# Second layer's first three gathers started before the last node rows are stored, with the missing rows added by one-hot matmuls

A Trainium2 kernel in raw Bass, reviewed for correctness before it was run.

## The reference

~~~python
import numpy as np
import jax
import jax.numpy as jnp
def _softmax(x, axis=-1):
    return jax.nn.softmax(x, axis=axis)
def _gelu(x):
    return jax.nn.gelu(x, approximate=True)
def _silu(x):
    return jax.nn.silu(x)
def _sigmoid(x):
    return jax.nn.sigmoid(x)
def _layernorm(x, axis=-1, eps=1e-05):
    m = jnp.mean(x, axis=axis, keepdims=True)
    v = jnp.var(x, axis=axis, keepdims=True)
    return (x - m) / jnp.sqrt(v + eps)
def _scatter_add(tgt, idx, src, axis=0):
    return tgt.at[idx].add(src)
def _segment_sum(src, seg, n):
    return jax.ops.segment_sum(src, seg, n)
kernel_name = 'mk_gnn_resnorm_d1_gnn_r8_82d4e1'
def setup_inputs(seed: int=0):
    np.random.seed(seed)
    _w = jnp.asarray
    def _rec_inputs():
        import jax
        import jax.numpy as jnp
        _gk = jax.random.key(seed)
        x = -0.000202 + 1 * jax.random.normal(jax.random.fold_in(_gk, 1), (12500, 128), jnp.float32)
        src = jax.random.randint(jax.random.fold_in(_gk, 2), (200000,), 0, 12500, jnp.int32)
        dst = jax.random.randint(jax.random.fold_in(_gk, 3), (200000,), 0, 12500, jnp.int32)
        _o = jnp.argsort(dst, stable=True)
        src = src[_o]
        dst = dst[_o]
        edge_attr_42 = 0.000171677 + 1.0001 * jax.random.normal(jax.random.fold_in(_gk, 11), (200000, 42), jnp.float32)
        edge_weight = jax.random.uniform(jax.random.fold_in(_gk, 13), (200000,), jnp.float32, 0.0, 0.999998)
        node_vec = jax.random.uniform(jax.random.fold_in(_gk, 14), (12500,), jnp.float32, 0.0, 0.999994)
        return (x, src, dst, edge_attr_42, edge_weight, node_vec)
    x, src, dst, edge_attr_42, edge_weight, node_vec = _rec_inputs()
    def _L0_gnn_setup():
        import jax, jax.numpy as jnp
        import numpy as np
        NODE_EMB_DIM = 16
        NUM_REL = 10
        def _rgcn_layer(x, src, dst, edge_type, w_rel, root, bias):
            N = x.shape[0]
            seg = dst * NUM_REL + edge_type
            xs = x[src]
            sums = jax.ops.segment_sum(xs, seg, num_segments=N * NUM_REL)
            cnt = jax.ops.segment_sum(jnp.ones(seg.shape, x.dtype), seg, num_segments=N * NUM_REL)
            mean = (sums / jnp.maximum(cnt, 1.0)[:, None]).reshape(N, NUM_REL, -1)
            return jnp.einsum('nrd,rdo->no', mean, w_rel) + x @ root + bias
        key = jax.random.key(seed)
        ks = jax.random.split(key, 10)
        N, E, C = (6250, 100000, 128)
        s = 1.0 / np.sqrt(C).astype(np.float32)
        x = jax.random.normal(ks[0], (N, C), jnp.float32)
        last_update = jax.random.uniform(ks[1], (N,), jnp.float32)
        t = jax.random.uniform(ks[2], (E,), jnp.float32)
        msg = jax.random.normal(ks[3], (E, 2 * NODE_EMB_DIM + NUM_REL), jnp.float32)
        w_rel1 = jax.random.normal(ks[4], (NUM_REL, C, C), jnp.float32) * s
        root1 = jax.random.normal(ks[5], (C, C), jnp.float32) * s
        b1 = jnp.zeros((C,), jnp.float32)
        w_rel2 = jax.random.normal(ks[6], (NUM_REL, C, C), jnp.float32) * s
        root2 = jax.random.normal(ks[7], (C, C), jnp.float32) * s
        b2 = jnp.zeros((C,), jnp.float32)
        edge_index = jax.random.randint(ks[8], (2, E), 0, N, dtype=jnp.int32)
        return dict(x=x, last_update=last_update, t=t, msg=msg, w_rel1=w_rel1, root1=root1, b1=b1, w_rel2=w_rel2, root2=root2, b2=b2, edge_index=edge_index)
    _L0_gnn_all = _L0_gnn_setup()
    _L0_gnn_in = {k: v for k, v in _L0_gnn_all.items() if k in ('w_rel1', 'root1', 'b1', 'w_rel2', 'root2', 'b2')}
    del _L0_gnn_all
    return {'x': x, 'src': src, 'dst': dst, 'edge_attr_42': edge_attr_42, 'edge_weight': edge_weight, 'node_vec': node_vec, 'L0_gnn_w_rel1': _L0_gnn_in['w_rel1'], 'L0_gnn_root1': _L0_gnn_in['root1'], 'L0_gnn_b1': _L0_gnn_in['b1'], 'L0_gnn_w_rel2': _L0_gnn_in['w_rel2'], 'L0_gnn_root2': _L0_gnn_in['root2'], 'L0_gnn_b2': _L0_gnn_in['b2']}
def reference(x, src, dst, edge_attr_42, edge_weight, node_vec, L0_gnn_w_rel1, L0_gnn_root1, L0_gnn_b1, L0_gnn_w_rel2, L0_gnn_root2, L0_gnn_b2):
    import jax
    import jax.numpy as jnp
    def _L0_gnn_ref(x, last_update, t, msg, w_rel1, root1, b1, w_rel2, root2, b2, edge_index):
        import jax, jax.numpy as jnp
        import numpy as np
        NODE_EMB_DIM = 16
        NUM_REL = 10
        def _rgcn_layer(x, src, dst, edge_type, w_rel, root, bias):
            N = x.shape[0]
            seg = dst * NUM_REL + edge_type
            xs = x[src]
            sums = jax.ops.segment_sum(xs, seg, num_segments=N * NUM_REL)
            cnt = jax.ops.segment_sum(jnp.ones(seg.shape, x.dtype), seg, num_segments=N * NUM_REL)
            mean = (sums / jnp.maximum(cnt, 1.0)[:, None]).reshape(N, NUM_REL, -1)
            return jnp.einsum('nrd,rdo->no', mean, w_rel) + x @ root + bias
        src, dst = (edge_index[0], edge_index[1])
        edge_type = jnp.argmax(msg[:, NODE_EMB_DIM:-NODE_EMB_DIM], axis=1).astype(jnp.int32)
        h = jax.nn.relu(_rgcn_layer(x, src, dst, edge_type, w_rel1, root1, b1))
        return _rgcn_layer(h, src, dst, edge_type, w_rel2, root2, b2)
    edge_index = jnp.stack([src, dst])
    x = _layernorm(x + _L0_gnn_ref(x, node_vec, edge_weight, edge_attr_42, L0_gnn_w_rel1, L0_gnn_root1, L0_gnn_b1, L0_gnn_w_rel2, L0_gnn_root2, L0_gnn_b2, edge_index), axis=-1)
    return x
_drawn_inputs = setup_inputs
def setup_inputs(seed=0):
    import zlib
    import numpy as np
    out = dict(_drawn_inputs(seed))
    spreads = {'L0_gnn_b1': (0.0, 0.1), 'L0_gnn_b2': (0.0, 0.386)}
    factors = {}
    for name, (base, spread) in spreads.items():
        noise = np.random.default_rng([zlib.crc32(name.encode()), seed]).standard_normal(out[name].shape)
        drawn = base * np.exp(spread * noise) if base else spread * noise
        out[name] = jnp.asarray(drawn.astype(out[name].dtype))
    for name, factor in factors.items():
        out[name] = (out[name] * factor).astype(out[name].dtype)
    return out
~~~

## The kernel before

This version passed the check below.

Parts that the change does not touch are left out, as marked.

~~~python
import concourse.bass as bass
from concourse import mybir
from contextlib import ExitStack
F32 = mybir.dt.float32
BF16 = mybir.dt.bfloat16
I32 = mybir.dt.int32
U32 = mybir.dt.uint32
ALU = mybir.AluOpType
ACT = mybir.ActivationFunctionType
AX = mybir.AxisListType
N = 12500
E = 200000
C = 128
R = 10
MSG = 42
TYPE0 = 16
P = 128
GT = 8
GE = GT * P
NGROUP = -(-E // GE)
GPAD = 2 * 4
NG = NGROUP + GPAD
W = 96
U = 4
TURNS = NGROUP // U
FARW = 512
NFAR = -(-N // FARW)
NCOL = NFAR * FARW
SPARE = N + 100
NBLOCK = -(-N // P)
NPAIR = NBLOCK // 2
LASTN = N - (NBLOCK - 1) * P
RC = R * C
YCHUNK = [(0, 512), (512, 512), (1024, 256)]
AHEAD = 3
LAG = 2
PADDST = 1.0e6
HALF = [(0, P), (P, NGROUP - P)]
LASTE = E - (NGROUP - 1) * GE
LASTP = LASTE // GT
TE = U * GE
XR = 4
XTURNS = (NBLOCK - XR) // XR
EPS = 1e-5
assert TURNS * U == NGROUP and NPAIR * 2 == NBLOCK and LASTP * GT == LASTE
def general_path(nc, ctx, branch_sems, x, src, dst, edge_attr, w_rel1, root1, b1, w_rel2, root2, b2, out, table1, table2,
# ... lines 47 to 49 left out
    with mem:
        def sb(name, shape, dt=F32):
            return mem.enter_context(nc.sbuf_tensor("g_" + name, shape, dt))
        def sem(name):
            shared = next(free, None)
            return ctx.enter_context(nc.semaphore("g_" + name)) if shared is None else shared
# ... lines 56 to 107 left out
        S = room[:, 0:2 * GT * W].rearrange("p (q j w) -> p q j w", q=2, j=GT)
# ... lines 109 to 113 left out
        ps_look = mem.enter_context(nc.psum_tensor("g_ps_look", [P, 2, 512], F32))
        ps_agg = mem.enter_context(nc.psum_tensor("g_ps_agg", [P, 512], F32))
        ps_cnt = mem.enter_context(nc.psum_tensor("g_ps_cnt", [P, 512], F32))
        ps_y = [mem.enter_context(nc.psum_tensor(f"g_ps_y{k}", [P, 512], F32)) for k in range(3)]
        ps_root = mem.enter_context(nc.psum_tensor("g_ps_root", [P, 512], F32))
# ... lines 119 to 182 left out
        NCONST = 10
# ... lines 184 to 206 left out
        SPANS = [(0, LAG, False), (LAG, TURNS, True)]
        def general_pool(pool):
# ... lines 209 to 221 left out
            for h, (g0, ng) in enumerate(HALF):
# ... lines 223 to 225 left out
                if full < ng:
                    pool.dma_start(dst_i[h][full:ng - 1, :], dst[(g0 + full) * GE:(g0 + ng - 1) * GE]
                                   .rearrange("(g k) -> g k", k=GE)).then_inc(groups_in, 16)
                    pool.dma_start(dst_i[h][ng - 1:ng, 0:LASTE], dst[E - LASTE:E].rearrange("(g k) -> g k", g=1)
                                   ).then_inc(groups_in, 16)
# ... lines 231 to 249 left out
            load_attr(pool, 0, done=first_attr)
            pool.wait_ge(attr_used, 1)
            load_attr(pool, 1, done=first_attr)
            pool.wait_ge(typed, 1)
            save_types(pool, 0, first_saved)
            for l in range(2):
                for stored in y_stored[0] + y_stored[1]:
                    pool.wait_ge(stored, 16 * NPAIR * (l + 1))
                with pool.Fori(0, TURNS) as i:
                    for s in range(U):
                        pool.wait_ge(idx_ready, i * U + (l * (NGROUP + U) + s + 1))
                        pool.sem_inc(held, 1)
                        for j in range(GT):
                            pool.indirect_dma_start(
                                out=rows[:, s, j, :], out_offset=None, in_=tables[l][:, :],
                                in_offset=bass.IndirectOffsetOnAxis(ap=idx_s[:, s, j:j + 1], axis=0)
                            ).then_inc(rows_in[s], 16)
                far = pool.value_load(flag_i[0:1, 1:2], min_val=0, max_val=1)
                with pool.If(far > 0):
# ... lines 269 to 275 left out
        def general_sp(sp):
# ... lines 277 to 304 left out
            def load_types(g, q, freed):
                if freed is not None:
                    sp.wait_ge(look_ready, freed)
                sp.dma_start(typ_oh[:, q, :], type_row[bass.ds(g, 1), :].to_broadcast([R, GE])
                             ).then_inc(typ_in[q], 16)
            def serve_turn(i, types=U, save=True, attr=True, last=False):
                for s in range(types):
                    if s == 2:
# ... lines 313 to 363 left out
        def general_act(act):
# ... lines 365 to 405 left out
            def give_indices(g, s):
                a_.copy(idx_s[:, s, :], tiles(idx_t, g)).then_inc(idx_ready, 1)
            def next_indices(l, i, s):
                act.wait_ge(agg_ready, i * U + (l * NGROUP + s + 1))
# ... lines 410 to 472 left out
        def general_pe(pe):
            t_ = nc.tensor
            def turn_x(w, r, n=P, first=False):
# ... lines 476 to 478 left out
                if not first:
                    pe.wait_ge(xt_done, w * XR + (r - 1))
                t_.transpose(ps_xt[q][:, 0:n], x_in[0:n, r, :], ident[0:n, 0:n]).then_inc(xt_ready, 1)
            def make_block(l, u, q, n, mid=None):
                b = u * 2 + q
# ... lines 484 to 547 left out
            def aggregate(l, i, s):
                pe.wait_ge(S_ready, i * U + (l * NGROUP + s + 1))
                pe.wait_ge(rows_in[s], i * (16 * GT) + (16 * GT * (l * TURNS + 1)))
                pe.wait_ge(agg_done, i * U + (l * NGROUP + s + 1))
                for j in range(GT):
# ... lines 553 to 619 left out
        def general_dve(dve):
# ... lines 621 to 634 left out
            for credited in (pre_done, cnt_done, fin_ready, fin_z, fin_out, *far_v):
                dve.sem_inc(credited, 1)
            v_.memset(dst_i[1][64:HALF[1][1], :], int(PADDST)).then_inc(pad_set, 1)
            v_.memset(dst_e[:, (NGROUP - 1) * GT:NG * GT], int(PADDST)).then_inc(pad_set, 1)
            v_.memset(idx_t[:, (NGROUP - 1) * GT:NG * GT], 0).then_inc(pad_set, 1)
            v_.memset(acc[:, N:NCOL], 0.0).then_inc(pad_set, 1)
# ... lines 641 to 653 left out
            NT = NGROUP * GT
# ... lines 655 to 665 left out
            G_ = NGROUP
# ... lines 667 to 720 left out
            with dve.If(stream < 1):
# ... lines 722 to 733 left out
                with dve.If(far > 0):
                    with dve.Fori(0, NT) as t:
# ... lines 736 to 739 left out
                        with dve.Fori(0, NFAR) as k:
                            dve.wait_ge(far_v[0], t * (NFAR + 1) + k + 2)
                            v_.tensor_scalar(far_hitb, iota_far[:, :], far_d[:, bass.ds(k, 1)], None,
                                             ALU.is_equal).then_inc(far_a[0], 1)
                            dve.wait_ge(far_b[0], t * NFAR + k + 1)
                            win = cnt[0:R, bass.ds(k * FARW, FARW)]
# ... lines 746 to 812 left out
            def far_sums(l):
                v = far_v[2 + l]
                dve.wait_ge(idx_ready, (l + 1) * (NGROUP + U))
                with dve.Fori(0, NT) as t:
                    dve.wait_ge(v, t * (NFAR + 1) + 1)
                    v_.tensor_copy(idx_s[:, 0, 0:1], idx_t[:, bass.ds(t, 1)]).then_inc(far_idx[l], 1)
                    far_windows(t).then_inc(v, 1)
                    with dve.Fori(0, NFAR) as k:
                        dve.wait_ge(v, t * (NFAR + 1) + k + 2)
                        v_.tensor_scalar(far_hit, iota_far[:, :], far_d[:, bass.ds(k, 1)],
                                         c_t[:, bass.ds(t, 1)], ALU.is_equal, ALU.mult).then_inc(far_a[2 + l], 1)
                        dve.wait_ge(far_b[2 + l], t * NFAR + k + 1)
                        win = acc[:, bass.ds(k * FARW, FARW)]
                        v_.tensor_tensor(win, ps_y[0][:, :], win, ALU.add).then_inc(v, 1)
                dve.wait_ge(v, NT * (NFAR + 1) + 1)
            FARSTEPS = 1 + GT * (NFAR + 5)
# ... lines 829 to 916 left out
TILES = -(-E // P)
LAPS = 14
HALVES = 2 * LAPS
OCTS = 7
HT = OCTS * GT
HQ = HT // 4
HN = 448
RN = 2 * HN
TPAD = HALVES * HT
QUADS = TPAD // 4
CHUNKS = -(-TILES // P)
FULLT = E // P
HALFT = E - FULLT * P
NATF = (CHUNKS - 1) * P
START = (0, 5, 12, 19)
WIDE = (13, 16, 18, 20)
WN = 20
TCOL = R * WN
QWIN = START[3] + WIDE[3]
USED = (R + 1) * QWIN
RING = RN + QWIN
HE = HT * P
NH = HN // 4
ENDN = N - (HALVES - 1) * HN
ENDE = E - (HALVES - 1) * HE
ENDP = ENDE // HT
ENDJ = ENDE - ENDP * HT
SHORT = TPAD - TILES
REALQ = -(-TILES // 4)
EARLY = 192
LATE = ENDN - EARLY
PARTS = HALVES + 1
BAND = 32
CROWS = 2 * BAND + R
assert LATE > 0 and LATE % 4 == 0
assert 0 < ENDN <= HN and ENDN % 4 == 0 and TPAD >= TILES and SHORT < GT
PE_ = mybir.EngineType.PE
DVE_ = mybir.EngineType.DVE
IN_RANGE = "the flag that chooses this path is computed from the same rows and bounds them"
def gnn_kernel(nc, x, src, dst, edge_attr, w_rel1, root1, b1, w_rel2, root2, b2, out, table1, table2,
               type_row, row_scratch):
    ctx = ExitStack()
    with ctx:
        def sb(name, shape, dt=F32):
            return ctx.enter_context(nc.sbuf_tensor(name, shape, dt))
        def ps(name, shape=(P, 512)):
            return ctx.enter_context(nc.psum_tensor(name, list(shape), F32))
        def sem(name):
            return ctx.enter_context(nc.semaphore(name))
# ... lines 966 to 1017 left out
        xt_in = sem("xt_in")
        root_done = sem("root_done")
        out_ready = sem("out_ready")
        outT_taken = sem("outT_taken")
        back_turned = sem("back_turned")
        h_ready = sem("h_ready")
        hT_saved = sem("hT_saved")
        rows_saved = sem("rows_saved")
        z_ready = sem("z_ready")
        z_sum = sem("z_sum")
        z_mid = sem("z_mid")
        z_sq = sem("z_sq")
        z_var = sem("z_var")
# ... lines 1031 to 1033 left out
        NCONST = 9
# ... lines 1035 to 1044 left out
        iota_c = sb("iota_c", [P, TCOL + WN])
        rev_r = sb("rev_r", [P, R])
        p4 = sb("p4", [P, 32])
        base4 = sb("base4", [P, P])
        sel = sb("sel", [CROWS, R, P], BF16)
        zero_f = sb("zero_f", [P, 1])
        zero_b = sb("zero_b", [P, USED], BF16)
        eps = sb("eps", [P, 1])
        bias = [sb(f"bias{l}", [P, 1]) for l in range(2)]
        half_row = sb("half_row", [1, QUADS])
        lap_row = sb("lap_row", [1, QUADS])
        low_row = sb("low_row", [1, QUADS])
        high_row = sb("high_row", [1, QUADS])
        nat_s = sb("nat_s", [P, CHUNKS, P])
        nat_d = sb("nat_d", [P, CHUNKS, P + 1])
        nat_r = nat_s
        base_s = sb("base_s", [P, CHUNKS])
# ... lines 1062 to 1081 left out
        S = sb("S", [P, 2, GT, TCOL])
# ... lines 1083 to 1106 left out
        sq_end = spare[0:LATE // 2, 1280:1280 + 2 * C].rearrange("p (c d) -> p c d", c=2)
        rc_f = [z[0:R, :, :].rearrange("p c d -> p (c d)") for z in (z_s, z_end)]
        ps_agg = [ps(f"ps_agg{q}", (P, 2, 512)) for q in range(2)]
        ps_bc = ps("ps_bc", (P, 2, 512))
        ps_out = ps("ps_out")
        ps_iota = ps("ps_iota")
        tp_bank = [ps_agg[q // 2][:, q % 2, :] for q in range(4)]
        late_bc = [ps_bc[:, 0, :], ps_bc[:, 1, :], ps_agg[1][:, 1, :], ps_agg[0][:, 0, :], ps_agg[0][:, 1, :]]
        late_out, late_back = ps_agg[1][:, 0, :], ps_bc[:, 0, :]
        htab = table2[0:N, :]
        hT_d = table1[0:P * 98, :].rearrange("(p a) c -> p (a c)", p=P)
        rc_d = table1[20000:20000 + CROWS * 49, :].rearrange("(p a) c -> p (a c)", p=CROWS)
        typ_d = type_row.rearrange("g e -> (g e)")
        def halves(eng, l, singly=1):
            n = l * HALVES
            for start, end in [(0, 1), (1, LAPS - singly), *((k, k + 1) for k in range(LAPS - singly, LAPS))]:
                if end - start == 1:
                    for b in (2 * start, 2 * start + 1):
# ... lines 1125 to 1137 left out
        def nodes_of(b):
            return ENDN if is_(b, HALVES - 1) else HN
        def part_rows(ap, b, lo, n):
            rows_ = ap[bass.ds(b * HN + lo, n), :]
            return rows_.rearrange("(p c) d -> p c d", c=4) if n == HN else rows_.rearrange("(c p) d -> p c d", c=2)
        def blocks(tile, n):
            return tile[0:n // 4, :, :] if n == HN else tile[0:n // 2, 0:2, :]
        END = HALVES - 1
        EARLY_PART, LATE_PART = (END, 0, EARLY), (END, EARLY, LATE)
# ... lines 1147 to 1151 left out
        def _(pool):
# ... lines 1153 to 1158 left out
            g_.affine_select(out=base4[:].rearrange("p (a c) -> p a c", c=4),
                             in_=base4[:].rearrange("p (a c) -> p a c", c=4), compare_op=ALU.not_equal, fill=1.0,
                             base=0, pattern=[[-4, P // 4], [0, 4]], channel_multiplier=1).then_inc(consts_done, 1)
            for tile, step, mult in ((iota_c, 1, 0), (p4, -4, 1)):
                g_.iota(tile[:], pattern=[[step, tile.shape[1]]], base=0, channel_multiplier=mult,
                        allow_small_or_imprecise_dtypes=True).then_inc(consts_done, 1)
            g_.iota(rev_r[:], pattern=[[-1, R]], base=R, channel_multiplier=0,
                    allow_small_or_imprecise_dtypes=True).then_inc(consts_done, 1)
            for tile, step, count in ((half_row, HN, HALVES), (lap_row, RN, LAPS)):
                g_.iota(tile[:].rearrange("a (l q) -> a l q", l=count), pattern=[[step, count], [0, QUADS // count]],
                        base=0, channel_multiplier=0, allow_small_or_imprecise_dtypes=True).then_inc(consts_done, 1)
            def gather(l, o, j, at):
                pool.indirect_dma_start(
                    out=rows[:, o, j, :], out_offset=None, in_=(x, htab)[l][:, :],
                    in_offset=bass.IndirectOffsetOnAxis(ap=at, axis=0)).then_inc(rows_in[o], 16)
            pool.wait_ge(first_in, 16)
            for j in range(GT):
                gather(0, 0, j, idx_0[:, j:j + 1])
            pool.wait_ge(idx_done, 1)
            for o in range(1, OCTS):
                for j in range(GT):
                    gather(0, o, j, idx_t[:, o * GT + j:o * GT + j + 1])
            pool.wait_ge(flags_done, 1)
            fast = pool.value_load(flag_i[0:1, 0:1], min_val=0, max_val=1)
            with pool.If(fast < 1):
                pool.wait_ge(clean, 1)
                general_pool(pool)
            with pool.If(fast > 0):
                for l in range(2):
                    if l:
                        pool.wait_ge(rows_saved, 16 * PARTS)
                    for b, before, with_it, par, past in halves(pool, l):
                        if l == 0 and is_(b, 0):
                            continue
                        for o in range(OCTS):
                            if o in (0, 4):
                                pool.wait_ge(idx_b if o else idx_a, before)
                                if not isinstance(b, int):
                                    pool.sem_inc(held, 1)
                            pool.wait_ge(agg_ready[o], before)
                            if not isinstance(b, int):
                                pool.sem_inc(held, 1)
                            for j in range(GT - SHORT if is_(b, HALVES - 1) and o == OCTS - 1 else GT):
                                gather(l, o, j, idx_s[:, par, o * GT + j:o * GT + j + 1])
        @blk.sync
        def _(sp):
            def load_natural(ap, nat, done):
                tile = nat[:, :, :].bitcast(I32)
                sp.dma_start(tile[:, 0:CHUNKS - 1, 0:P], ap[0:NATF * P].rearrange("(k p c) -> p k c", p=P, c=P)
                             ).then_inc(done, 16)
# ... lines 1209 to 1222 left out
            def load_x(b, n=HN):
                sp.dma_start(blocks(x_in, n), part_rows(x, b, 0, n)).then_inc(x_in_done, 16)
            def load_x_end():
                sp.dma_start(x_end[:, :, :], part_rows(x, *LATE_PART)).then_inc(x_end_in, 16)
            sp.wait_ge(pad_set, 2)
            load_natural(src, nat_s, src_in)
# ... lines 1229 to 1238 left out
            with sp.If(fast > 0):
# ... lines 1240 to 1247 left out
                    sp.wait_ge(typ_saved, times)
                    hold(b)
                    sp.dma_start(typ_n[:, :], flat.rearrange("(t e) -> t e", e=P)).then_inc(typ_in, 16)
                def save_part(b, lo, n, made, rows_from):
                    sp.wait_ge(h_ready, made)
                    hold(b)
                    sp.dma_start(part_rows(htab, b, lo, n), blocks(rows_from, n)).then_inc(rows_saved, 16)
                    sp.wait_ge(outT_taken, made)
                    hold(b)
                    sp.dma_start(hT_d[:, bass.ds(b * HN + lo, n)], (outT if n == HN else outT_end)[:, lo:lo + n]
                                 ).then_inc(hT_saved, 16)
                def save_counts(b, made):
                    sp.wait_ge(cnt_ready, made)
                    hold(b)
                    sp.dma_start(rc_d[:, bass.ds(b * (HN // 2), nodes_of(b) // 2)],
                                 rc_b[:, 0:nodes_of(b)].bitcast(F32)).then_inc(cnt_saved, 16)
                turn_typ(0, 1, 16)
                for b, before, with_it, par, past in halves(sp, 0, singly=2):
                    last = is_(b, HALVES - 1)
                    if isinstance(b, int):
                        nth, times = with_it + 1, with_it * 16 + 16
                    else:
                        nth, times = sp.snap(with_it + 1), sp.snap(with_it * 16 + 16)
                    if not (isinstance(b, int) and b >= HALVES - 2):
                        sp.wait_ge(attr_used, with_it)
                        hold(b)
                        load_attr(b + 2, par)
# ... lines 1275 to 1277 left out
                    if not is_(b, 0):
                        sp.wait_ge(xt_turned, before)
                        hold(b)
                    load_x(b, EARLY if last else HN)
                    if last:
                        load_x_end()
                    if not is_(b, 0):
                        save_counts(b - 1, before)
                        save_part(b - 1, 0, HN, before, h_s)
                save_part(*EARLY_PART, PARTS - 1, h_early)
                save_part(*LATE_PART, PARTS, z_end)
                save_counts(END, PARTS)
                sp.wait_ge(hT_saved, 16 * PARTS)
                sp.wait_ge(cnt_saved, 16 * HALVES)
                def save_out(b, lo, n, made, rows_from):
                    sp.wait_ge(o_ready, made)
                    hold(b)
                    sp.dma_start(part_rows(out, b, lo, n), blocks(rows_from, n)).then_inc(rows_saved, 16)
                sp.wait_ge(xt_turned, HALVES)
                load_x_end()
                for b, before, with_it, par, past in halves(sp, 1, singly=1):
                    n = nodes_of(b)
                    if not (isinstance(b, int) and b < 2):
                        save_out(b - 2, 0, HN, sp.snap(before - (HALVES + 1)) if not isinstance(b, int) else b - 1, o_s)
                    sp.wait_ge(bc_ready[4], past)
                    hold(b)
                    sp.dma_start(rc_b[:, 0:n].bitcast(F32), rc_d[:, bass.ds(b * (HN // 2), n // 2)]
                                 ).then_inc(cnt_in, 16)
                    sp.wait_ge(root_done, past)
                    hold(b)
                    sp.dma_start(xt_s[:, 0:n], hT_d[:, bass.ds(b * HN, n)]).then_inc(xt_in, 16)
                    if not is_(b, 0):
                        sp.wait_ge(z_ready, sp.snap(before - HALVES) if not isinstance(b, int) else b)
                        hold(b)
                    load_x(b, EARLY if is_(b, END) else HN)
                save_out(END - 1, 0, HN, END, o_s)
                save_out(*EARLY_PART, END + 1, z_s)
                save_out(*LATE_PART, END + 2, z_end)
                sp.wait_ge(rows_saved, 2 * 16 * PARTS)
        @blk.scalar
        def _(act):
# ... lines 1319 to 1350 left out
            with act.If(fast > 0):
                A = 4 * GT
# ... lines 1353 to 1356 left out
                def clear(par, n, made):
                    act.wait_ge(scaled[4], made)
                    lo = par * HN
                    a_.copy(ring[:, :, lo:lo + n], zero_f[:, 0:1].rearrange("p (a u) -> p a u", a=1)
                            .to_broadcast([P, R + 1, n])).then_inc(ring_zeroed, 1)
                def take_xt(b, before, with_it):
                    n = nodes_of(b)
# ... lines 1364 to 1368 left out
                    a_.copy(xt_s[:, 0:n], ps_out[:, 0:n]).then_inc(xt_ready, 1)
                def take_out(l, b, lo, n, prev, made, saved, bank=ps_out):
                    act.wait_ge(out_ready, made)
                    if prev is not None:
                        act.wait_ge(back_turned, prev)
                    if saved is not None:
                        act.wait_ge(hT_saved, saved)
                    if not isinstance(b, int):
                        act.sem_inc(held, 1)
                    a_.activation((outT if n == HN else outT_end)[:, lo:lo + n], bank[:, 0:n],
                                  (ACT.Relu, ACT.Identity)[l], bias=bias[l][:, 0:1]).then_inc(outT_taken, 1)
                def take_rows(b, n, made, saved, to, bank=ps_out):
                    act.wait_ge(back_turned, made)
                    if saved is not None:
                        act.wait_ge(rows_saved, saved)
                    if not isinstance(b, int):
                        act.sem_inc(held, 1)
                    p, c, _ = blocks(to, n).shape
                    a_.copy(blocks(to, n).rearrange("p c d -> p (c d)"), bank[0:p, 0:c * C]).then_inc(h_ready, 1)
                def square(n, made, z=z_s):
                    act.wait_ge(z_mid, made)
                    a_.activation(blocks(sq_s if n == HN else sq_end, n), blocks(z, n), ACT.Square).then_inc(z_sq, 1)
                def root_of_variance(n, made, st=stat):
                    p, c, _ = blocks(z_s, n).shape
                    act.wait_ge(z_var, made)
                    a_.activation(st[0:p, 2, 0:c], st[0:p, 1, 0:c], ACT.Sqrt, bias=eps[0:p, 0:1],
                                  scale=1.0 / C).then_inc(z_std, 1)
                act.wait_ge(bias_in, 32)
                act.wait_ge(small_set, 1)
                give(1, 1, 0)
                act.wait_ge(comb_ready, 1)
# ... lines 1400 to 1465 left out
        def _(pe):
# ... lines 1467 to 1482 left out
            pe.wait_ge(nat_ready, 4)
            t_.transpose(ps_bc[0:1, 0, 0:P], sorted_p[:, 0:1], ident[:, :]).then_inc(row_turned, 1)
            pe.wait_ge(flags_done, 1)
            fast = pe.value_load(flag_i[0:1, 0:1], min_val=0, max_val=1)
# ... lines 1487 to 1489 left out
            with pe.If(fast > 0):
# ... lines 1491 to 1493 left out
                def turn_types(made, times, b=0):
# ... lines 1495 to 1497 left out
                    hold(b)
                    t_.transpose(ps_bc[:, 0, 0:HT], typ_n[:, :], ident[0:HT, 0:HT]).then_inc(typ_turned, 1)
                def aggregate(l, b, par, o, h):
                    bank = ps_agg[(par + o) % 2][:, h, :]
# ... lines 1502 to 1546 left out
                    return [ap[:, c * (n // 2):(c + 1) * (n // 2)] for c in range(2)]
                def turn_x(from_, lo, n):
                    for c, cols in enumerate(columns(ps_out, lo, n)):
                        m = cols.shape[1]
                        ins = t_.transpose(cols, from_[0:m, c, :], ident[0:m, 0:m])
                    return ins
                def transform(l, lo, n, what, made, bank=ps_out):
                    for r in what:
                        if r < 0:
                            t_.matmul(bank[:, 0:n], lhsT=root[l][:, :], rhs=xt_s[:, lo:lo + n], start=True, stop=False
                                      ).then_inc(root_done, 1)
                        else:
                            if r % 2 == 0:
                                pe.wait_ge(scaled[r // 2], made)
                            ins = t_.matmul(bank[:, 0:n], lhsT=wall[l][:, r, :], rhs=mean[:, r, lo:lo + n],
                                            start=False, stop=(r == R - 1))
                            if r == R - 1:
# ... lines 1564 to 1569 left out
                SPREADS = {(1, 0): 0, (1, 1): 1, (2, 0): 2, (2, 1): 3, (3, 0): 4}
                TYPES = {(2, 0): (-1, 0, 1), (2, 1): (2, 3), (3, 0): (4, 5), (3, 1): (6, 7), (4, 0): (8, 9)}
                END_TYPES = {(2, 0): (-1, 0, 1), (2, 1): (2, 3), (3, 0): (4, 5, 6, 7), (3, 1): (8, 9)}
                def first_part(l, past):
                    early = past + 1
                    if l == 0:
# ... lines 1576 to 1578 left out
                        turn_x(x_in, 0, EARLY)
                        turn_x(x_end, EARLY, LATE).then_inc(xt_turned, 1)
                    for k in range(5):
                        spread_part(l, 0, EARLY, k, early, ps_bc[:, k % 2, :],
# ... lines 1583 to 1590 left out
                    transform(l, 0, EARLY, range(2, R), early)
                pe.wait_ge(small_set, 1)
                turn_types(None, 16)
                for l in range(2):
                    pe.wait_ge(weights_in[l], 32)
                    if l:
                        pe.wait_ge(h_ready, PARTS)
                    for b, before, with_it, par, past in halves(pe, l):
                        known = isinstance(b, int)
                        last = is_(b, END)
                        n = l * HALVES
                        landed = with_it * P if known else pe.snap(with_it * P)
                        some = not is_(b, 0)
                        prev = past - 1 if known else pe.snap(past - 1)
# ... lines 1605 to 1610 left out
                            done, times = before, pe.snap(before * 16)
                        for o in range(OCTS):
                            pe.wait_ge(S_ready[o], with_it)
                            if o == OCTS - 1 and (l or last):
                                gone = SHORT * 16 * (l + last)
                                pe.wait_ge(rows_in[o], landed - gone if known else pe.snap(landed - gone))
                            else:
                                pe.wait_ge(rows_in[o], landed)
                            for h in range(quads_of(b, o)):
                                aggregate(l, b, par, o, h)
                                if some and (o, h) in SPREADS:
                                    spread(l, SPREADS[o, h], past, times)
                                types = END_TYPES if last else TYPES
# ... lines 1624 to 1660 left out
        def _(dve):
            v_ = nc.vector
            steps = [0]
            def link(ins):
                steps[0] += 1
                ins.then_inc(own, 1)
                dve.wait_ge(own, steps[0])
            v_.memset(nat_s[:, CHUNKS - 1, :].bitcast(I32), 0).then_inc(pad_set, 1)
            v_.memset(nat_d[:, CHUNKS - 1, :].bitcast(I32), int(PADDST)).then_inc(pad_set, 1)
            v_.memset(first_q[:, :].bitcast(I32), N).then_inc(pad_set, 1)
            v_.memset(zero_f[:, :], 0.0).then_inc(pad_set, 1)
            v_.memset(eps[:, :], EPS)
# ... lines 1673 to 1676 left out
            dve.wait_ge(src_in, 48)
            v_.tensor_copy(nat_s[:, :, :], nat_s[:, :, :].bitcast(I32)).then_inc(nat_ready, 1)
            for q, bank in enumerate(tp_bank):
                n = min(4 * P, TPAD - 4 * P * q)
# ... lines 1681 to 1771 left out
            with dve.If(fast > 0):
                def hold(b):
                    if not isinstance(b, int):
                        dve.sem_inc(held, 1)
                def make_types(par, landed, nth, saved):
                    a = attr[:, par, :, TYPE0:TYPE0 + R]
                    dve.wait_ge(attr_in[par], landed)
                    v_.tensor_reduce(out=amax[:, :], in_=a, op=ALU.max, axis=AX.X).then_inc(attr_max, 1)
                    dve.wait_ge(attr_max, nth)
                    v_.tensor_tensor(ahit[:, :, :], a, bc(amax[:, :], HT, R), ALU.is_equal).then_inc(attr_used, 1)
                    dve.wait_ge(attr_used, nth)
                    v_.tensor_tensor(ahit[:, :, :], ahit[:, :, :], bc1(rev_r[:, :], HT, R), ALU.mult
                                     ).then_inc(attr_rev, 1)
                    dve.wait_ge(attr_rev, nth)
                    if saved is not None:
                        dve.wait_ge(typ_saved, saved)
                    v_.tensor_reduce(out=typ_p[:, :], in_=ahit[:, :, :], op=ALU.max, axis=AX.X).then_inc(typ_ready, 1)
                def take_types(b, par, nth, saved):
                    cols = bass.ds(b * HT, HT)
                    dve.wait_ge(typ_turned, nth)
                    if saved is not None:
                        dve.wait_ge(comb_saved, saved)
                        hold(b)
                    v_.scalar_tensor_tensor(out=comb_b[:, par, :], in0=ps_bc[:, 0, 0:HT], scalar=-float(WN),
# ... lines 1796 to 1798 left out
                    v_.tensor_tensor(hit[:, par, :, :], bc1(ps_iota[:, TCOL:TCOL + WN], HT, WN),
                                     bc(rel_t[:, cols], HT, WN), ALU.is_equal).then_inc(typ_taken, 1)
                def make_S(par, o, used, sl):
                    if used is not None:
# ... lines 1803 to 1821 left out
                def fold(l, l_first, before, with_it):
# ... lines 1823 to 1827 left out
                    dve.wait_ge(fold_done, before)
                def reciprocals(par, lo, n, made, last_made, saved):
                    f0, f1 = (f[:, 0:n] for f in rc_f)
                    if last_made is not None:
                        dve.wait_ge(cnt_ready, last_made)
                        dve.wait_ge(cnt_saved, saved)
                    v_.tensor_scalar(f0, ring[0:R, R, par * HN + lo:par * HN + lo + n], 1.0, None, ALU.max
                                     ).then_inc(rc_step[0], 1)
# ... lines 1836 to 1839 left out
                    dve.wait_ge(rc_step[2], made)
                    v_.tensor_tensor(f0, f1, rc_b[0:R, lo:lo + n], ALU.subtract).then_inc(rc_step[3], 1)
                    dve.wait_ge(rc_step[3], made)
                    v_.tensor_copy(rc_b[BAND:BAND + R, lo:lo + n], f0)
# ... lines 1844 to 1872 left out
                def spread_of(n, nth, st=stat):
# ... lines 1874 to 1876 left out
                    v_.tensor_reduce(out=st[0:p, 1, 0:c], in_=sq, op=ALU.add, axis=AX.X).then_inc(z_var, 1)
                def normalise(b, n, nth, saved, z=z_s, st=stat, to=o_s):
                    z, to = blocks(z, n), blocks(to, n)
                    p, c, _ = z.shape
                    dve.wait_ge(z_std, nth)
                    v_.reciprocal(st[0:p, 3, 0:c], st[0:p, 2, 0:c]).then_inc(z_rstd, 1)
                    dve.wait_ge(z_rstd, nth)
                    if saved is not None:
                        dve.wait_ge(rows_saved, saved)
                    hold(b)
                    v_.tensor_tensor(to, z, st[0:p, 3, 0:c].rearrange("p (c u) -> p c u", u=1)
                                     .to_broadcast([p, c, C]), ALU.mult).then_inc(o_ready, 1)
                dve.wait_ge(ring_clear, 1)
                make_types(0, 16, 1, None)
                take_types(0, 0, 1, None)
                dve.wait_ge(comb_ready, 1)
                make_S(0, 0, None, 0)
                for l in range(2):
                    if l:
                        dve.sem_inc(fold_read, 2)
                        dve.sem_inc(fold_done, 2)
                        dve.wait_ge(rows_saved, 16 * PARTS)
                    for b, before, with_it, par, past in halves(dve, l):
                        known = isinstance(b, int)
                        last = is_(b, HALVES - 1)
                        some = not is_(b, 0)
                        _, pos = nc.values_load_multi_w_load_instructions(
                            pos_i[0:1, bass.ds(b * HQ, HQ)], engines=(DVE_,), min_val=0, max_val=RN - 1,
# ... lines 1905 to 1908 left out
                        for o in range(OCTS):
# ... lines 1910 to 1932 left out
                                dve.wait_ge(ring_zeroed, before)
                            if l == 1 and last and o == 5:
                                normalise(END - 1, HN, END, (end - 2) * 16)
                                centre(END, EARLY, END + 1, END, end, (x_in_done, 2 * HALVES * 16))
                                spread_of(EARLY, END + 1)
                                normalise(END, EARLY, END + 1, None, to=z_s)
                            add_sums(l, b, par, o, pos, before, with_it)
                            if some and o == 0 and l == 0:
                                dve.wait_ge(added[0][1], with_it)
                                reciprocals(1 - par, 0, HN, past, None if is_(b, 1) else prev,
                                            None if is_(b, 1) else (prev * 16 if known else dve.snap(prev * 16)))
                            if some and o in (1, 2):
                                scale(b, 1 - par, 0, HN, 2 * o - 1, None, past)
# ... lines 1946 to 1979 left out
_INS = ['x', 'src', 'dst', 'edge_attr_42', 'L0_gnn_w_rel1', 'L0_gnn_root1', 'L0_gnn_b1',
        'L0_gnn_w_rel2', 'L0_gnn_root2', 'L0_gnn_b2']
def kernel(**inputs):
# ... lines 1983 to 1988 left out
    for name in _INS:
        a = _np.ascontiguousarray(inputs[name])
        arrays[f"in_{name}_dram"] = a
        args.append(nc.dram_tensor(f"in_{name}_dram", a.shape, _mybir.dt.from_np(a.dtype), kind="ExternalInput").ap())
    out = nc.dram_tensor("out_0_dram", (N, C), F32, kind="ExternalOutput").ap()
    table1 = nc.dram_tensor("table1", (N * R, C), F32, kind="Internal").ap()
    table2 = nc.dram_tensor("table2", (N * R, C), F32, kind="Internal").ap()
    type_row = nc.dram_tensor("type_row", (NGROUP, GE), F32, kind="Internal").ap()
    row_scratch = nc.dram_tensor("row_scratch", (2, NGROUP), F32, kind="Internal").ap()
# ... lines 1998 to 2001 left out
~~~

## The change

The first gathers of layer two waited until every row of layer one had been stored. The change keeps a second copy of the hidden table, `h_ahead`, whose last `LATE` = 212 rows are zero, and lets the first `AHEAD` = 3 octs of half 0 gather from it as soon as the early rows are saved. The late rows these octs miss are added afterwards: a one-hot of the source index is multiplied with `z_end` into `ps_bc`, and VectorE adds the result to `rows`. This should hide the last store behind gathers that are already running.

~~~diff
--- before.py
+++ after.py
@@ -944,8 +944,9 @@
 SHORT = TPAD - TILES
 REALQ = -(-TILES // 4)
 EARLY = 192
 LATE = ENDN - EARLY
+AHEAD = 3
 PARTS = HALVES + 1
 BAND = 32
 CROWS = 2 * BAND + R
 assert LATE > 0 and LATE % 4 == 0
@@ -1020,8 +1021,15 @@
         out_ready = sem("out_ready")
         outT_taken = sem("outT_taken")
         back_turned = sem("back_turned")
         h_ready = sem("h_ready")
+        zero_rows = sem("zero_rows")
+        ahead_saved = sem("ahead_saved")
+        late_src = sem("late_src")
+        late_src_read = sem("late_src_read")
+        late_hit = sem("late_hit")
+        late_rows = sem("late_rows")
+        rows_mended = sem("rows_mended")
         hT_saved = sem("hT_saved")
         rows_saved = sem("rows_saved")
         z_ready = sem("z_ready")
         z_sum = sem("z_sum")
@@ -1047,9 +1055,9 @@
         p4 = sb("p4", [P, 32])
         base4 = sb("base4", [P, P])
         sel = sb("sel", [CROWS, R, P], BF16)
         zero_f = sb("zero_f", [P, 1])
-        zero_b = sb("zero_b", [P, USED], BF16)
+        zero_b = sb("zero_b", [P, USED + 1], BF16)
         eps = sb("eps", [P, 1])
         bias = [sb(f"bias{l}", [P, 1]) for l in range(2)]
         half_row = sb("half_row", [1, QUADS])
         lap_row = sb("lap_row", [1, QUADS])
@@ -1112,11 +1120,15 @@
         ps_iota = ps("ps_iota")
         tp_bank = [ps_agg[q // 2][:, q % 2, :] for q in range(4)]
         late_bc = [ps_bc[:, 0, :], ps_bc[:, 1, :], ps_agg[1][:, 1, :], ps_agg[0][:, 0, :], ps_agg[0][:, 1, :]]
         late_out, late_back = ps_agg[1][:, 0, :], ps_bc[:, 0, :]
-        htab = table2[0:N, :]
-        hT_d = table1[0:P * 98, :].rearrange("(p a) c -> p (a c)", p=P)
-        rc_d = table1[20000:20000 + CROWS * 49, :].rearrange("(p a) c -> p (a c)", p=CROWS)
+        htab, h_ahead = table2[0:N, :], table1[0:N, :]
+        hT_d = table2[20000:20000 + P * 98, :].rearrange("(p a) c -> p (a c)", p=P)
+        rc_d = table2[40000:40000 + CROWS * 49, :].rearrange("(p a) c -> p (a c)", p=CROWS)
+        late_hits = [attr[0:LATE // 2, 1, :, :].rearrange("p t m -> p (t m)")[:, 0:2 * GE]
+                     .rearrange("p (c e) -> p c e", c=2)]
+        late_hits = [(late_hits[0][:, 0, :], late_hits[0][:, 1, :]),
+                     tuple(t[0:LATE // 2, :, :].rearrange("p k c -> p (k c)")[:, 0:GE] for t in (nat_s, nat_d))]
         typ_d = type_row.rearrange("g e -> (g e)")
         def halves(eng, l, singly=1):
             n = l * HALVES
             for start, end in [(0, 1), (1, LAPS - singly), *((k, k + 1) for k in range(LAPS - singly, LAPS))]:
@@ -1166,11 +1178,11 @@
                     allow_small_or_imprecise_dtypes=True).then_inc(consts_done, 1)
             for tile, step, count in ((half_row, HN, HALVES), (lap_row, RN, LAPS)):
                 g_.iota(tile[:].rearrange("a (l q) -> a l q", l=count), pattern=[[step, count], [0, QUADS // count]],
                         base=0, channel_multiplier=0, allow_small_or_imprecise_dtypes=True).then_inc(consts_done, 1)
-            def gather(l, o, j, at):
+            def gather(l, o, j, at, table=htab):
                 pool.indirect_dma_start(
-                    out=rows[:, o, j, :], out_offset=None, in_=(x, htab)[l][:, :],
+                    out=rows[:, o, j, :], out_offset=None, in_=(x, table)[l][:, :],
                     in_offset=bass.IndirectOffsetOnAxis(ap=at, axis=0)).then_inc(rows_in[o], 16)
             pool.wait_ge(first_in, 16)
             for j in range(GT):
                 gather(0, 0, j, idx_0[:, j:j + 1])
@@ -1185,22 +1197,26 @@
                 general_pool(pool)
             with pool.If(fast > 0):
                 for l in range(2):
                     if l:
-                        pool.wait_ge(rows_saved, 16 * PARTS)
+                        pool.wait_ge(zero_rows, 16)
+                        pool.wait_ge(ahead_saved, 16 * HALVES)
                     for b, before, with_it, par, past in halves(pool, l):
                         if l == 0 and is_(b, 0):
                             continue
                         for o in range(OCTS):
                             if o in (0, 4):
                                 pool.wait_ge(idx_b if o else idx_a, before)
                                 if not isinstance(b, int):
                                     pool.sem_inc(held, 1)
+                            if l and is_(b, 0) and o == AHEAD:
+                                pool.wait_ge(rows_saved, 16 * PARTS)
                             pool.wait_ge(agg_ready[o], before)
                             if not isinstance(b, int):
                                 pool.sem_inc(held, 1)
                             for j in range(GT - SHORT if is_(b, HALVES - 1) and o == OCTS - 1 else GT):
-                                gather(l, o, j, idx_s[:, par, o * GT + j:o * GT + j + 1])
+                                gather(l, o, j, idx_s[:, par, o * GT + j:o * GT + j + 1],
+                                       h_ahead if is_(b, 0) and o < AHEAD else htab)
         @blk.sync
         def _(sp):
             def load_natural(ap, nat, done):
                 tile = nat[:, :, :].bitcast(I32)
@@ -1250,8 +1266,10 @@
                     sp.dma_start(typ_n[:, :], flat.rearrange("(t e) -> t e", e=P)).then_inc(typ_in, 16)
                 def save_part(b, lo, n, made, rows_from):
                     sp.wait_ge(h_ready, made)
                     hold(b)
+                    if lo == 0:
+                        sp.dma_start(part_rows(h_ahead, b, lo, n), blocks(rows_from, n)).then_inc(ahead_saved, 16)
                     sp.dma_start(part_rows(htab, b, lo, n), blocks(rows_from, n)).then_inc(rows_saved, 16)
                     sp.wait_ge(outT_taken, made)
                     hold(b)
                     sp.dma_start(hT_d[:, bass.ds(b * HN + lo, n)], (outT if n == HN else outT_end)[:, lo:lo + n]
@@ -1260,8 +1278,14 @@
                     sp.wait_ge(cnt_ready, made)
                     hold(b)
                     sp.dma_start(rc_d[:, bass.ds(b * (HN // 2), nodes_of(b) // 2)],
                                  rc_b[:, 0:nodes_of(b)].bitcast(F32)).then_inc(cnt_saved, 16)
+                def load_late_src(o):
+                    sp.dma_start(late_hits[o % 2][0].bitcast(I32), src[o * GE:(o + 1) * GE]
+                                 .rearrange("(a e) -> a e", a=1).to_broadcast([LATE // 2, GE])).then_inc(late_src, 16)
+                sp.wait_ge(small_set, 1)
+                sp.dma_start(h_ahead[N - LATE:N, :].rearrange("r c -> (r c)").rearrange("(p k) -> p k", p=P),
+                             zero_b[:, 0:2 * LATE].bitcast(F32)).then_inc(zero_rows, 16)
                 turn_typ(0, 1, 16)
                 for b, before, with_it, par, past in halves(sp, 0, singly=2):
                     last = is_(b, HALVES - 1)
                     if isinstance(b, int):
@@ -1280,8 +1304,11 @@
                         hold(b)
                     load_x(b, EARLY if last else HN)
                     if last:
                         load_x_end()
+                        sp.wait_ge(attr_used, HALVES)
+                        for o in range(2):
+                            load_late_src(o)
                     if not is_(b, 0):
                         save_counts(b - 1, before)
                         save_part(b - 1, 0, HN, before, h_s)
                 save_part(*EARLY_PART, PARTS - 1, h_early)
@@ -1294,8 +1321,11 @@
                     hold(b)
                     sp.dma_start(part_rows(out, b, lo, n), blocks(rows_from, n)).then_inc(rows_saved, 16)
                 sp.wait_ge(xt_turned, HALVES)
                 load_x_end()
+                for o in range(2, AHEAD):
+                    sp.wait_ge(late_rows, o - 1)
+                    load_late_src(o)
                 for b, before, with_it, par, past in halves(sp, 1, singly=1):
                     n = nodes_of(b)
                     if not (isinstance(b, int) and b < 2):
                         save_out(b - 2, 0, HN, sp.snap(before - (HALVES + 1)) if not isinstance(b, int) else b - 1, o_s)
@@ -1380,8 +1410,11 @@
                 def take_rows(b, n, made, saved, to, bank=ps_out):
                     act.wait_ge(back_turned, made)
                     if saved is not None:
                         act.wait_ge(rows_saved, saved)
+                        if not isinstance(b, int):
+                            act.sem_inc(held, 1)
+                        act.wait_ge(ahead_saved, saved)
                     if not isinstance(b, int):
                         act.sem_inc(held, 1)
                     p, c, _ = blocks(to, n).shape
                     a_.copy(blocks(to, n).rearrange("p c d -> p (c d)"), bank[0:p, 0:c * C]).then_inc(h_ready, 1)
@@ -1549,8 +1582,18 @@
                     for c, cols in enumerate(columns(ps_out, lo, n)):
                         m = cols.shape[1]
                         ins = t_.transpose(cols, from_[0:m, c, :], ident[0:m, 0:m])
                     return ins
+                def rows_of_late(o):
+                    pe.wait_ge(late_hit, o + 1)
+                    if o:
+                        pe.wait_ge(rows_mended, o)
+                    for j in range(GT):
+                        for c, hits in enumerate(late_hits[o % 2]):
+                            ins = t_.matmul(ps_bc[:, j // 4, (j % 4) * C:(j % 4 + 1) * C],
+                                            lhsT=hits[:, j * P:(j + 1) * P], rhs=z_end[:, c, :],
+                                            start=(c == 0), stop=(c == 1))
+                    ins.then_inc(late_rows, 1)
                 def transform(l, lo, n, what, made, bank=ps_out):
                     for r in what:
                         if r < 0:
                             t_.matmul(bank[:, 0:n], lhsT=root[l][:, :], rhs=xt_s[:, lo:lo + n], start=True, stop=False
@@ -1594,8 +1637,9 @@
                 for l in range(2):
                     pe.wait_ge(weights_in[l], 32)
                     if l:
                         pe.wait_ge(h_ready, PARTS)
+                        rows_of_late(0)
                     for b, before, with_it, par, past in halves(pe, l):
                         known = isinstance(b, int)
                         last = is_(b, END)
                         n = l * HALVES
@@ -1613,8 +1657,12 @@
                             pe.wait_ge(S_ready[o], with_it)
                             if o == OCTS - 1 and (l or last):
                                 gone = SHORT * 16 * (l + last)
                                 pe.wait_ge(rows_in[o], landed - gone if known else pe.snap(landed - gone))
+                            elif l and is_(b, 0) and o < AHEAD:
+                                pe.wait_ge(rows_mended, o + 1)
+                                if o + 1 < AHEAD:
+                                    rows_of_late(o + 1)
                             else:
                                 pe.wait_ge(rows_in[o], landed)
                             for h in range(quads_of(b, o)):
                                 aggregate(l, b, par, o, h)
@@ -1885,8 +1933,23 @@
                         dve.wait_ge(rows_saved, saved)
                     hold(b)
                     v_.tensor_tensor(to, z, st[0:p, 3, 0:c].rearrange("p (c u) -> p c u", u=1)
                                      .to_broadcast([p, c, C]), ALU.mult).then_inc(o_ready, 1)
+                def find_late(o):
+                    ids, more = late_hits[o % 2]
+                    dve.wait_ge(late_src, 16 * (o + 1))
+                    for c, hits in ((1, more), (0, ids)):
+                        ins = v_.tensor_scalar(hits, ids.bitcast(I32), p4[0:LATE // 2, 0:1],
+                                               float(N - LATE + c * (LATE // 2)), ALU.subtract, ALU.is_equal)
+                        if c:
+                            ins.then_inc(late_src_read, 1)
+                            dve.wait_ge(late_src_read, o + 1)
+                    ins.then_inc(late_hit, 1)
+                def mend_rows(o):
+                    dve.wait_ge(rows_in[o], (HALVES + 1) * P)
+                    dve.wait_ge(late_rows, o + 1)
+                    have = rows[:, o, :, :].rearrange("p (u j) c -> p u (j c)", u=2)
+                    v_.tensor_tensor(have, ps_bc[:, :, :], have, ALU.add).then_inc(rows_mended, 1)
                 dve.wait_ge(ring_clear, 1)
                 make_types(0, 16, 1, None)
                 take_types(0, 0, 1, None)
                 dve.wait_ge(comb_ready, 1)
@@ -1894,9 +1957,9 @@
                 for l in range(2):
                     if l:
                         dve.sem_inc(fold_read, 2)
                         dve.sem_inc(fold_done, 2)
-                        dve.wait_ge(rows_saved, 16 * PARTS)
+                        mend_rows(0)
                     for b, before, with_it, par, past in halves(dve, l):
                         known = isinstance(b, int)
                         last = is_(b, HALVES - 1)
                         some = not is_(b, 0)
@@ -1935,8 +1998,15 @@
                                 normalise(END - 1, HN, END, (end - 2) * 16)
                                 centre(END, EARLY, END + 1, END, end, (x_in_done, 2 * HALVES * 16))
                                 spread_of(EARLY, END + 1)
                                 normalise(END, EARLY, END + 1, None, to=z_s)
+                            if l == 0 and last and o == 5:
+                                for k in range(2):
+                                    find_late(k)
+                            if l == 1 and is_(b, 0) and o + 1 < AHEAD:
+                                if o + 1 >= 2:
+                                    find_late(o + 1)
+                                mend_rows(o + 1)
                             add_sums(l, b, par, o, pos, before, with_it)
                             if some and o == 0 and l == 0:
                                 dve.wait_ge(added[0][1], with_it)
                                 reciprocals(1 - par, 0, HN, past, None if is_(b, 1) else prev,
~~~

## The check

The check is the build for the chip, then a run in the instruction-level simulator with its race detector on. The run must end, and the outputs must be finite and agree with the reference within bounds. The ways it can end:

A. it passes
B. a data race: two accesses to the same memory (SBUF, PSUM or DRAM) that nothing orders, a PSUM bank conflict among them
C. a semaphore race: a wait that different increments can meet, or an increment or clear that is not ordered with a wait and can change what the wait sees
D. deadlock or hang: instructions wait on each other for ever, whether the build finds the cycle, the simulator stops, or the run times out
E. NaN or inf turns up in an output or on the way
F. wrong values: finite, but they differ from the reference by more than the check allows
G. a read of memory that was never written or still holds another tile's data, or an access out of bounds
H. the build refuses the kernel: no space, an operand or instruction that the hardware rules do not allow, or a check of the builder such as low-precision accumulation
I. the chip stops the program with an error

## The review, before the run

**Tables.** `h_ahead` is `table1[0:N]`. Parts 0..26 and the early part fill rows 0..12287, and the zero DMA fills 12288..12499, which is 128 × 212 fp32. `zero_b[:, 0:2 * LATE]` is 424 bf16 columns, and the width `USED + 1` = 430 makes the bitcast even. `hT_d` (20000..32543) and `rc_d` (40000..43625) now lie in `table2`, clear of `htab`. Pool waits `zero_rows` 16 and `ahead_saved` 16·28. There are 28 calls with `lo == 0`, so the total is exact. From `o == AHEAD` it waits `rows_saved` 16·29. Safe.

**Index layout.** `LATE_PART` uses "(c p)" with c=2, so `z_end[p, c]` is row 12288 + 106c + p. `find_late` tests src − p == 12288 + 106c. Column j·128+p of the one-hot lands on partition p of tile j, as in `rows[:, o, j, :]`. Values stay below 12500, exact in fp32. Safe.

**PSUM.** Each group in `ps_bc` finishes (c=0, c=1) before the next `start` in its bank, so clearing the written bits loses nothing. `h_ready >= PARTS` orders the first write after `late_back` is read. `rows_of_late(o)` waits `rows_mended >= o`. The first `spread` of layer two follows `rows_mended >= 3`. No bank conflict found.

**rows.** `mend_rows` waits `rows_in[o]` ≥ 29·128, the full count for o < 6. PE waits `rows_mended`, and the next gather waits `agg_ready`. Ordered.

**Deadlock.** DVE mends oct 0 before its loop. PE issues `rows_of_late(1)` before aggregating oct 0, and DVE mends oct 1 before `add_sums(0)`. Source block 2 needs `late_rows >= 1`, which PE gives first. SP reaches the first two loads after `xt_turned >= 27` and `attr_used >= 28`; neither should need DVE beyond oct 5 of half 27. No cycle found.

**Buffer reuse.** `attr[:, 1]` is free after the 28th `attr_used`. `nat_s` and `nat_d` look dead after preparation. Overwriting `ids` in place is guarded by `late_src_read`. Block 2 overwrites block 0 only after `late_rows >= 1`. The removed DVE wait on `rows_saved` is replaced by the chain pool → gather 3 → PE → DVE before `z_s` or `z_end` changes.

**`take_rows`.** `ahead_saved` rises with `rows_saved` for parts 0..26, and each next part waits for the previous one, so one store is in flight at each partial wait.

**`late_src`, the least trusted place.** In the last half SP runs `for o in range(2): load_late_src(o)` with no wait between the two. Both DMAs add 16 to the one semaphore `late_src`. DVE then runs `dve.wait_ge(late_src, 16 * (o + 1))`, so `find_late(0)` passes at 16 while up to 32 may come.

The Trainium skill's page "DMA: Bandwidth & Descriptors" says completion is not FIFO per issuing engine. It also says two DMAs in flight on one semaphore can jointly fill a count meant for the first. The value 16 can therefore come from block 1 in `nat_s`, or from parts of both, while block 0 in `attr` is still landing. Nothing else on `late_src` orders block 0 before `find_late(0)` reads it.

The visible rest of the kernel avoids this pattern. `attr_in[par]` and `rows_in[o]` are one semaphore per slot, `weights_in` and `bias_in` are waited at their full totals, and partial waits on stores have one transfer outstanding. The third load is fine, because by then DVE has passed 32. A detector that asks which increments can meet a wait should report the 16. Timing would probably hide it in the values.

**Left open by omitted lines.** The partition count of `z_end` must be 106 to match `hits`, and the old uses of `zero_b` must not take its whole width.

Chances: A 0.30, B 0.08, C 0.46, D 0.04, E 0.01, F 0.03, G 0.02, H 0.06, I 0.00.

Forecast: C

## The result

The version failed with a semaphore race.

~~~text
SemaphoreRace: DVE (I-11021) waits for semaphore $205 late_src >= 16, which can be met by SP (I-3248) (incremented it to 16) and also by SP (I-3249) (incremented it to 32): on hardware the wait may pass after either.
~~~

## The repair

A later version passed the same check. Against the failing version:

~~~diff
--- before.py
+++ after.py
@@ -1930,19 +1930,19 @@
                     v_.reciprocal(st[0:p, 3, 0:c], st[0:p, 2, 0:c]).then_inc(z_rstd, 1)
                     dve.wait_ge(z_rstd, nth)
                     if saved is not None:
                         dve.wait_ge(rows_saved, saved)
                     hold(b)
                     v_.tensor_tensor(to, z, st[0:p, 3, 0:c].rearrange("p (c u) -> p c u", u=1)
                                      .to_broadcast([p, c, C]), ALU.mult).then_inc(o_ready, 1)
                 def find_late(o):
                     ids, more = late_hits[o % 2]
-                    dve.wait_ge(late_src, 16 * (o + 1))
+                    dve.wait_ge(late_src, 16 * max(o + 1, 2))
                     for c, hits in ((1, more), (0, ids)):
                         ins = v_.tensor_scalar(hits, ids.bitcast(I32), p4[0:LATE // 2, 0:1],
                                                float(N - LATE + c * (LATE // 2)), ALU.subtract, ALU.is_equal)
                         if c:
                             ins.then_inc(late_src_read, 1)
                             dve.wait_ge(late_src_read, o + 1)
                     ins.then_inc(late_hit, 1)
                 def mend_rows(o):
                     dve.wait_ge(rows_in[o], (HALVES + 1) * P)
~~~

## Why

**The fault.** Two transfers share one semaphore, and a wait counts only the first of them. In the last half of layer one, SP runs

`for o in range(2):`
`    load_late_src(o)`

Each call starts one DMA that ends in `.then_inc(late_src, 16)`. No wait stands between the two calls, so both transfers can be in flight together. They go to different memory: block 0 to the view of `attr[:, 1]`, block 1 to the view of `nat_s`.

On DVE, `find_late(k)` runs for k = 0 and 1 at `l == 0 and last and o == 5`. Its wait is `dve.wait_ge(late_src, 16 * (o + 1))`. For block 0 that is 16, for block 1 it is 32, and for block 2 it is 48.

**The message.** Only `find_late(0)` waits for 16, so that is the wait named. The two increments named, to 16 and to 32, come from SP instructions with neighbouring numbers. That fits the two loads issued one after the other.

The wait is meant to say that block 0 has landed. Starting from 0, the semaphore can also reach 16 through block 1 alone, or through a share of each. No other wait on `late_src` makes `find_late(0)` wait for block 0's transfer. SP's `sp.wait_ge(attr_used, HALVES)` only protects the old contents of `attr` from the load.

The wrong order that `late_src` alone leaves open would be this:
- SP issues both loads.
- Block 1 finishes, or parts of both do, and `late_src` reaches 16.
- As far as `late_src` alone tells, DVE could read `ids` while block 0 is still landing and compare stale bytes.
- By that count alone, DVE could then write one-hots over `ids` in place, where the rest of block 0 may still arrive.

**The repair.** The single changed line is `dve.wait_ge(late_src, 16 * max(o + 1, 2))`. The waits become 32, 32 and 48.

- Block 0 now waits for 32. Block 2 is loaded only after `sp.wait_ge(late_rows, o - 1)` with o = 2, that is `late_rows >= 1`. That needs `rows_of_late(0)`, which waits for `late_hit >= 1`, which comes from `find_late(0)`. Until this wait has passed, only blocks 0 and 1 can add to the semaphore. Their sum is exactly 32, so 32 means both have landed.
- Block 1's wait for 32 is then already met when DVE comes to it.
- Block 2 needs 48, the total of all three loads.

This cures the fault and does not merely silence the check: no partial sum over two open transfers is awaited on `late_src` any more. DVE may start on block 0 a little later. A separate semaphore for each of the two buffers would also make the count plain, but that was not run.

Nothing else changed. The split tables, the zero rows, the matmuls into `ps_bc`, the addition into `rows` and the new waits on `ahead_saved` are the same in the version that passed, so they are not the cause.

**Not settled.** The run does not show whether the values would have been wrong in the failing version. Nor does it show how far block 0's data had come when the wait passed.

## On a chip

In a kernel where only `late_src` ordered the load before its reader, it could do harm: the wait could pass early, and then the one-hots are built from stale bytes or overwritten by late source ids, which can give wrong rows without an error. The Trainium skill's page "DMA: Bandwidth & Descriptors" reports stale reads on trn2 when two DMAs in flight share a semaphore. By its rule for HWDGE, if both sides carry 106 as the slowest dimension, each load uses 2 engines and the sequencer adds the other 14 at once, so two issued loads stand at 28 before any data has landed (not run).

## The review in hindsight

The review chose the right letter and the right wait. The deciding step was to set "with no wait between the two" on SP beside `16 * (o + 1)` on DVE: "`find_late(0)` passes at 16 while up to 32 may come." It also said that nothing else on `late_src` orders block 0 before its reader.

Two steps were stated without their grounds. "Timing would probably hide it in the values" was said without working out how many engines each load uses. `LATE // 2` is 106, whose largest divisor up to 16 is 2, so by the skill's rule 28 could be counted as soon as both loads are issued.

"The third load is fine, because by then DVE has passed 32" was right as far as the printed code shows, but gave no chain of waits. In that version `late_rows >= 1` led back to `find_late(0)`, which waited for 16. The wait for 32 is covered because SP first waits for `h_ready` at `PARTS` in `save_part(*LATE_PART, PARTS, z_end)`, and those rows need sums that DVE adds after `find_late(1)`. The repair makes the claim follow from `late_rows` alone.

## What to carry to other kernels

When a change issues several DMAs on one semaphore, list for each wait all transfers that can have added to the semaphore before the wait passes, finished ones included. The awaited value must be the sum of all their increments, unless each transfer left out was started only after the counted ones were waited for; without that, a smaller value does not say which transfer has landed. Either wait for the full sum before using any of the buffers, or keep one semaphore per buffer in flight, or let each next transfer wait for the previous one, so that one is in flight at each partial wait, as the stores here do. Issue order on one engine does not give the first transfer the first 16 counts.
